# A change to a kernel

A Trainium2 kernel in raw Bass for eight cores. Each change is traced through the code before it is run; then its result is given, and at the end why.

## The inputs

From the reference program:

~~~python
kernel_name = 'mk_seq_postln_d1_jaxref_r4_db0c2b'
~~~

The reference program's inputs, by name, type and shape, before any split over the cores:

~~~text
L0_attn_hidden_states: float32 [2, 2048, 512]
L0_attn_Wq: float32 [512, 512]
L0_attn_bq: float32 [512]
L0_attn_Wk: float32 [256, 512]
L0_attn_bk: float32 [256]
L0_attn_Wv: float32 [256, 512]
L0_attn_bv: float32 [256]
L0_attn_Wo: float32 [512, 512]
L0_attn_bo: float32 [512]
L0_attn_rand_matrix: float32 [16, 32]
L0_ffn_gate_W_packed: int32 [4096, 256]
L0_ffn_gate_scales: float32 [4096, 16]
L0_ffn_up_W_packed: int32 [4096, 256]
L0_ffn_up_scales: float32 [4096, 16]
L0_ffn_down_W_packed: int32 [512, 2048]
L0_ffn_down_scales: float32 [512, 128]
~~~

## The kernel

This version passes the check below. Parts that the changes do not touch are left out, as marked.

~~~python
from contextlib import ExitStack
import concourse.bass as bass
from concourse import mybir
ALU = mybir.AluOpType
ACT = mybir.ActivationFunctionType
AX = mybir.AxisListType
F32 = mybir.dt.float32
F16 = mybir.dt.float16
I32 = mybir.dt.int32
U16 = mybir.dt.uint16
U8 = mybir.dt.uint8
F8 = mybir.dt.float8e5
P = 128
CORES = 8
HID = 512
HEADS = 16
KV_HEADS = 8
GROUP = HEADS // KV_HEADS
D = HID // HEADS
E = D // 2
BATCH = 2
SEQ = 2048
TOKENS = BATCH * SEQ
MLP = 4096
TB = TOKENS // CORES
QUARTERS = SEQ // TB
TT = TB // P
KT = HID // P
KVW = KV_HEADS * D
QKV = HID + 2 * KVW
HALF_HEADS = HEADS // 2
HALF_ROWS = TB // 2
QK_JOBS = (KVW + HID) // P
JOBS_OF = (range(0, 4), range(4, 6))
NORM_HEADS = KV_HEADS + HEADS
FIRST_HEADS = KV_HEADS + HALF_HEADS
UNITS = 2 * TT
CH = 512
CHUNKS = MLP // CH
NT = CH // P
UC = 512
UNIT_KINDS = (("hidden", 0), ("hidden", 1), ("hidden", 2), ("down", 0), ("hidden", 3), ("down", 1))
UPC = len(UNIT_KINDS)
ALL_UNITS = CHUNKS * UPC
UW = 2 * UC
WBUF = UPC * 2 * UW
HALVES = ((0, 0), (0, 1), (1, 0))
W_SCALE = 256.0
X1_SCALE = 1024.0
FFN_SCALE = 256.0
INTER_SCALE = 0.25
G_SCALE = X1_SCALE * FFN_SCALE
FP4_BITS = 2.0 ** 14
LN_EPS = 1e-5
NORM_EPS = 1e-6
TWO_PI = 6.283185307179586
HALF_TURN = 3.1415925
ROUND = 1.5 * 2.0 ** 23
GELU_C = 0.7978845608028654
GELU_A = 0.044715
RSQRT_SEED = float(0x5F3759DF - (2 << 23) - (1 << 31))
WARM_UPS = 10
PAIRS = HALF_HEADS * KV_HEADS
SCORE_SCALE = -2.0 * GROUP / D
SCORE_SHIFT = GROUP * E / D / SCORE_SCALE
O_SCALE = 8.0
ATT_SCALE = SCORE_SCALE / (O_SCALE * W_SCALE)
C_IDENT = 0
C_ONES4 = C_IDENT + P
ONES_AT = FIRST_HEADS - 4
C_SIGN = C_ONES4 + 2 * FIRST_HEADS - 4
C_BIAS = C_SIGN + 1
C_END = C_BIAS + QK_JOBS
S_SUM, S_MEAN, S_SQUARES, S_VAR, S_ROOT, S_STEP, S_DEV, S_VAR64, S_SHIFT, S_EPS, S_END = range(0, 44, 4)
BOTH = ((0, HALF_ROWS), (HALF_ROWS, TB))
HALF_TURNS_FROM = 0
TURNS = ([(0, nt, lo, hi) for lo, hi in BOTH for nt in range(NT)] +
# ... lines 78 to 80 left out
LAST = len(TURNS)
def downs_before(turn):
    return sum((hi - lo) // P for _, _, lo, hi in TURNS[:max(turn, 0)])
def last_turn(chunk, row=None):
    return max(t for t, (c, _, lo, hi) in enumerate(TURNS) if c == chunk and (row is None or lo <= row < hi))
def turn_that_held(turn):
    _, nt, lo, hi = TURNS[turn]
    return max((t for t in range(turn) if TURNS[t][1] == nt and TURNS[t][2] < hi and lo < TURNS[t][3]), default=-1)
def unit_of(chunk, kind, n):
    return chunk * UPC + UNIT_KINDS.index((kind, n))
def units_of_turn(turn):
    return UNIT_PLAN.get(turn, ())
class Own:
    def __init__(self, eng, sem):
        self.eng, self.sem, self.n = eng, sem, 0
    def tick(self, ins):
        ins.then_inc(self.sem, 1)
        self.n += 1
    def wait(self, but=0):
        self.eng.wait_ge(self.sem, self.n - but)
    def done(self, ins):
        self.tick(ins)
        self.wait()
def build(nc, xblk, x_rows, wqkv_d, wo_d, r_d, consts_d, bv_d, bo_d, table_d, codes_d, scales_d, out):
    with ExitStack() as ctx:
        def sb(name, cols, dt=F32):
            return ctx.enter_context(nc.sbuf_tensor(name, [P, cols], dt))
        def sem(name):
            return ctx.enter_context(nc.semaphore(name))
        def carve(t, off, cols, dt=F32):
            size = 2 if t.dtype == F16 else 4
            nbytes = cols * (2 if dt in (F16, U16) else 4)
            v = t[:, off // size:(off + nbytes) // size]
            return v if t.dtype == dt else v.bitcast(dt)
        WCOLS = QKV // 2
        PART = KT * WCOLS
        ZA = sb("zone_a", HALF_HEADS * KV_HEADS * TT * D)
        ZB = sb("zone_b", QK_JOBS * 3 * TB)
        ZC = sb("zone_c", 2 * 2 * PART, F16)
        ZD = sb("zone_d", 4 * HALF_HEADS * KV_HEADS * E)
        W0 = sb("weights_0", WBUF, F16)
        XT = sb("x_transposed", 2 * KT * TB, F16)
        WO = sb("wo_rows", KT * HID)
        XROWS = sb("rows", TT * HID)
        TAB = sb("rotary_table", 2 * TB)
        ANG = sb("angles", 512 + TT * KV_HEADS * E + HALF_HEADS * E)
        V = sb("values", TT * KVW)
        OT = sb("o_transposed", 2 * KT * P)
        CODES = sb("code_ring", 2 * UC, I32)
        SCL = sb("scale_ring", 2 * UC)
        C8 = sb("codes8", 2 * UC, U8)
        BITS = sb("fp4_bits", 2 * UW, U8)
        SIGN = sb("fp4_sign", UW, U8)
# ... lines 134 to 137 left out
        MISC = sb("misc", sum(n for _, n in misc_cols))
# ... lines 139 to 148 left out
        score = part_of["score"].rearrange("p (u n) -> p u n", u=UNITS)
# ... lines 150 to 161 left out
        dif = ZD[:, :].rearrange("p (u n) -> p u n", u=4)
# ... lines 163 to 174 left out
        def heads_of(half):
            return 4 * len(JOBS_OF[half])
        def unit_weights(u, half):
            base = ((u % UPC) * 2 + half) * UW
            return weights[(u // UPC) % 3][:, base:base + UW]
        def hidden_weight(c, m, kt, half, nt):
            base = (kt % 2) * UC + (kt // 2 * 2 + m) * P
            return unit_weights(unit_of(c, "hidden", nt), half)[:, base:base + P]
        def down_weight(c, nt, half):
            return unit_weights(unit_of(c, "down", nt // 2), half)[:, (nt % 2) * UC:(nt % 2 + 1) * UC]
        def two(t, n, cols):
            return t[:, (n % 2) * cols:(n % 2 + 1) * cols]
        def by_nibble(v):
            return v.rearrange("p (n c) -> p n c", n=2)
        bank = [ctx.enter_context(nc.psum_tensor(f"bank{b}", [P, 512], F32))[:, :] for b in range(8)]
# ... lines 190 to 202 left out
        x_hi, x_lo = sem("x_hi"), sem("x_lo")
        wqkv_hi, wqkv_lo = sem("wqkv_hi"), sem("wqkv_lo")
        prepared = sem("prepared")
        job_ready, rotated = sem("job_ready"), sem("rotated")
        value_ready, value_used = sem("value_ready"), sem("value_used")
        squared = sem("squared")
        norm_summed, norm_ready, norm_turned = sem("norm_summed"), sem("norm_ready"), sem("norm_turned")
        norm_used = sem("norm_inverted")
        feat_ready, feat_used = sem("feat_ready"), sem("feat_used")
        dif_ready, dif_ready_pool, dif_used = sem("dif_ready"), sem("dif_ready_pool"), sem("dif_used")
        pool_angles_ready = sem("pool_angles_ready")
        sin_ready, sin2_ready = sem("sin_ready"), sem("sin2_ready")
        score_ready = sem("score_ready")
        prod_ready, prod_ready_pool = sem("prod_ready"), sem("prod_ready_pool")
        sum_ready = sem("sum_ready")
        ot_hi, ot_kept, ot_lo, ot_lo_pool = sem("ot_hi"), sem("ot_kept"), sem("ot_lo"), sem("ot_lo_pool")
        wo_scaled, wo_hi, wo_lo = sem("wo_scaled"), sem("wo_hi"), sem("wo_lo")
        att_ready, x1_ready, tr_ready = sem("att_ready"), sem("x1_ready"), sem("tr_ready")
        x1_hi, x1_lo = sem("x1_hi"), sem("x1_lo")
        c8_ready, w32_ready = sem("c8_ready"), sem("w32_ready")
        weight_hi, weight_lo = sem("weight_hi"), sem("weight_lo")
        gate_ready, up_ready = sem("gate_ready"), sem("up_ready")
        gate_squared, z_ready, tanh_ready = sem("gate_squared"), sem("z_ready"), sem("tanh_ready")
        inter_ready, inter_hi, inter_lo = sem("inter_ready"), sem("inter_hi"), sem("inter_lo")
        down_ready = sem("down_ready")
        mean_ready, spread_ready = sem("mean_ready"), sem("spread_ready")
        deviation_ready, x1_shift_ready = sem("deviation_ready"), sem("x1_shift_ready")
        shift_ready, out_ready, out_shifted = sem("shift_ready"), sem("out_ready"), sem("out_shifted")
        out_written = sem("out_written")
        own_sem, own_dq_sem = sem("vector_own"), sem("vector_own_dequant")
        block = ctx.enter_context(nc.Block())
        def ge(eng, semaphore, value):
            if value > 0:
                eng.wait_ge(semaphore, value)
        def stat_of(base, of_rows):
            return stat[:, base + of_rows.start:base + of_rows.stop]
        def raw_score(u):
            if u in POOL_UNITS:
                return score[:, u, :]
            at = DVE_UNITS.index(u)
            return score_bank[:, at * PAIRS:(at + 1) * PAIRS]
        def product_operands(n):
            rt, tt = divmod(n, TT)
            half, quarter = divmod(rt, 2)
            shape = [P, HALF_HEADS // 2, KV_HEADS, D]
            heads = slice(quarter * (HALF_HEADS // 2), (quarter + 1) * (HALF_HEADS // 2))
            return (prod[half][:, heads, :, tt, :],
                    raw_score(half * TT + tt).rearrange("p (h g) -> p h g", g=KV_HEADS)[:, heads, :].unsqueeze(3)
                    .to_broadcast(shape),
                    val[:, tt, :].rearrange("p (g d) -> p g d", d=D).unsqueeze(1).to_broadcast(shape))
        def difference_operands(u, queries):
            shape = [P, HALF_HEADS, KV_HEADS, E]
            return (dif[:, u % 4, :].rearrange("p (h g e) -> p h g e", h=HALF_HEADS, g=KV_HEADS),
                    queries.rearrange("p (h e) -> p h e", e=E).unsqueeze(2).to_broadcast(shape),
                    key_angles[:, u % TT, :].rearrange("p (g e) -> p g e", e=E).unsqueeze(1).to_broadcast(shape))
        def differences_by_vector(below):
            return below - sum(1 for u in POOL_DIFFERENCES if u < below)
        def products_by(pool, below):
            order = [n for step, n in (POOL_ORDER if pool else VECTOR_ORDER) if step == "product"]
            return max(i + 1 for i, n in enumerate(order) if n < below)
        @block.sync
        def _(sp):
            def load_weights(c, k):
                sp.dma_start(wraw[:, c, k, :], wqkv_d[c, k]).then_inc(wraw_loaded[c][k], 16)
# ... lines 267 to 272 left out
            def load_unit(u):
                ge(sp, c8_ready, u - 1)
                sp.dma_start(two(CODES, u, UC), codes_d[u]).then_inc(codes_loaded[u % 2], 16)
                ge(sp, w32_ready, u - 1)
                sp.dma_start(two(SCL, u, UC), scales_d[u]).then_inc(scales_loaded[u % 2], 16)
            load_unit(0)
# ... lines 279 to 286 left out
            for rt in range(TT):
                if rt == TT - 1:
                    sp.wait_ge(out_ready, 1)
                else:
                    sp.wait_ge(out_shifted, rt + 1)
                sp.dma_start(out[rt * P:(rt + 1) * P, :], rows[:, rt, :]).then_inc(out_written, 16)
            sp.wait_ge(out_written, 16 * TT)
        @block.gpsimd
        def _(pool):
            def x_low(k):
                pool.wait_ge(x_hi, k + 1)
                nc.gpsimd.tensor_tensor(xt[:, 1, k, :], xs[:, k, :], xt[:, 0, k, :], ALU.subtract).then_inc(x_lo, 1)
            def rows_bias(rt):
                if rt == 0:
                    pool.wait_ge(biases_loaded, 16 * 2)
                    pool.wait_ge(rows_loaded, 16)
                nc.gpsimd.tensor_tensor(rows[:, rt, :], rows[:, rt, :], bo, ALU.add).then_inc(rows_biased, 1)
            for k in range(KT):
                x_low(k)
            def product(n):
                rt, tt = divmod(n, TT)
                pool.wait_ge(score_ready, POOL_UNITS.index(rt // 2 * TT + tt) + 1)
                pool.wait_ge(value_used, tt // 2 + 1)
                to, scores, values = product_operands(n)
                nc.gpsimd.tensor_tensor(to, scores, values, ALU.mult).then_inc(prod_ready_pool, 1)
            def difference(u):
                pool.wait_ge(pool_angles_ready, 1)
                to, of_queries, of_keys = difference_operands(u, pool_queries)
                nc.gpsimd.tensor_tensor(to, of_queries, of_keys, ALU.subtract).then_inc(dif_ready_pool, 1)
            def wo_low(_):
                pool.wait_ge(wo_hi, 1)
                nc.gpsimd.tensor_tensor(wo_halves[:, 1], wo, wo_halves[:, 0], ALU.subtract).then_inc(wo_lo, 1)
            def turned_low(rt):
                pool.wait_ge(ot_kept, rt - TT // 2 + 1)
                nc.gpsimd.tensor_tensor(ot[:, rt % 2, 1, :], ot32[:, rt % 2, :], ot[:, rt % 2, 0, :],
                                        ALU.subtract).then_inc(ot_lo_pool, 1)
            steps = {"wo_low": wo_low, "turned_low": turned_low, "rows_bias": rows_bias, "product": product, "dif": difference}
            for step, n in POOL_ORDER:
                steps[step](n)
        @block.scalar
        def _(act):
            def weights_high(c, k):
                act.wait_ge(wraw_loaded[c][k], 16)
                nc.scalar.activation(wqkv[:, c, 0, k, :], wraw[:, c, k, :], ACT.Copy, scale=W_SCALE).then_inc(wqkv_hi, 1)
            def square(k):
                act.wait_ge(job_ready, k + 1)
                nc.scalar.activation(squares[:, k, :], job[k], ACT.Square, bias=biases[:, k:k + 1]).then_inc(squared, 1)
            def root(half):
                act.wait_ge(norm_summed, half + 1)
                count = heads_of(half)
                nc.scalar.activation(roots[0:count, :], norm_bank[0:count, :], ACT.Sqrt).then_inc(norm_ready, 1)
            def sine(u):
                if u in POOL_DIFFERENCES:
                    act.wait_ge(dif_ready_pool, 1)
                else:
                    act.wait_ge(dif_ready, differences_by_vector(u + 1))
                nc.scalar.activation(dif[:, u % 4, :], dif[:, u % 4, :], ACT.Sin, scale=HALF_TURN).then_inc(sin_ready, 1)
                act.wait_ge(sin_ready, u + 1)
                nc.scalar.activation(dif[:, u % 4, :], dif[:, u % 4, :], ACT.Square).then_inc(sin2_ready, 1)
            def rescore(u):
                act.wait_ge(dif_used, u + 1)
                nc.scalar.activation(score[:, u, :], score[:, u, :], ACT.Copy,
                                     bias=SCORE_SHIFT).then_inc(score_ready, 1)
            def wo_split(k):
                if k == 0:
                    act.wait_ge(wo_loaded, 16)
                    act.wait_ge(value_ready, 2)
                    act.wait_ge(job_ready, QK_JOBS)
                nc.scalar.activation(wo[:, k, :], wo[:, k, :], ACT.Copy, scale=W_SCALE).then_inc(wo_scaled, 1)
                act.wait_ge(wo_scaled, k + 1)
                last = nc.scalar.activation(wo_halves[:, 0, k, :], wo[:, k, :], ACT.Copy)
                if k == KT - 1:
                    last.then_inc(wo_hi, 1)
            def turned(rt):
                act.wait_ge(sum_ready, rt + 1)
                ge(act, att_ready, rt - 1)
                nc.scalar.activation(ot[:, rt % 2, 0, :], row_bank[rt], ACT.Copy, scale=O_SCALE).then_inc(ot_hi, 1)
                if rt >= TT // 2:
                    nc.scalar.activation(ot32[:, rt % 2, :], row_bank[rt], ACT.Copy, scale=O_SCALE).then_inc(ot_kept, 1)
            def keep_high(rt):
                act.wait_ge(tr_ready, rt + 1)
                nc.scalar.activation(xt[:, 0, :, rt * P:(rt + 1) * P], row_bank[rt].rearrange("p (k n) -> p k n", k=KT),
                                     ACT.Copy, scale=X1_SCALE).then_inc(x1_hi, 1)
            def narrow(u):
                act.wait_ge(codes_loaded[u % 2], 16 * (u // 2 + 1))
                ge(act, w32_ready, u - 1)
                nc.scalar.activation(two(C8, u, UC),
                                     two(CODES, u, UC).bitcast(U8).rearrange("p (n four) -> p n four", four=4)[:, :, 0],
                                     ACT.Copy).then_inc(c8_ready, 1)
            def weight_high(u):
                act.wait_ge(w32_ready, u + 1)
                chunk = u // UPC
                if u % UPC == 0:
                    if chunk == 1:
                        act.wait_ge(sum_ready, TT // 2)
                    elif chunk == 2:
                        act.wait_ge(sum_ready, TT)
                    elif chunk >= 3:
                        act.wait_ge(down_ready, downs_before(last_turn(chunk - 3) + 1))
                nc.scalar.activation(unit_weights(u, 0), two(W32, u, UW), ACT.Copy).then_inc(weight_hi, 1)
            def gate_square(t):
                _, _, lo, hi = TURNS[t]
                act.wait_ge(gate_ready, t + 1)
                ge(act, inter_ready, t - 1)
                nc.scalar.activation(zbuf[:, t % 2, lo:hi], gate[t % 2][:, lo:hi], ACT.Square,
                                     scale=GELU_A ** 0.5 / G_SCALE).then_inc(gate_squared, 1)
            def tanh(t):
                _, _, lo, hi = TURNS[t]
                act.wait_ge(z_ready, t + 1)
                nc.scalar.activation(zbuf[:, t % 2, lo:hi], zbuf[:, t % 2, lo:hi], ACT.Tanh,
                                     scale=GELU_C / G_SCALE).then_inc(tanh_ready, 1)
            def spread(n):
                norm, rt = divmod(n, TT)
                act.wait_ge(mean_ready, n + 1)
                nc.scalar.activation(row_bank[rt], rows[:, rt, :], ACT.Square, bias=stat[:, S_MEAN + rt:S_MEAN + rt + 1],
                                     accum_out=stat[:, S_SQUARES + rt:S_SQUARES + rt + 1]).then_inc(spread_ready, 1)
            def deviation(of_rows, norm):
                act.wait_ge(spread_ready, norm * TT + of_rows.stop)
                nc.scalar.activation(stat_of(S_DEV, of_rows), stat_of(S_SQUARES, of_rows), ACT.Sqrt,
                                     bias=stat[:, S_EPS:S_EPS + 1], scale=4.0 / HID).then_inc(deviation_ready, 1)
            def standardise_x1(rt):
                act.wait_ge(x1_shift_ready, 1)
                nc.scalar.activation(rows[:, rt, :], rows[:, rt, :], ACT.Identity, bias=stat[:, S_SHIFT + rt:S_SHIFT + rt + 1],
                                     scale=stat[:, S_ROOT + rt:S_ROOT + rt + 1]).then_inc(x1_ready, 1)
            def standardise(rt):
                act.wait_ge(shift_ready, rt // 2 + 1)
                nc.scalar.activation(rows[:, rt, :], rows[:, rt, :], ACT.Identity, bias=stat[:, S_SHIFT + rt:S_SHIFT + rt + 1],
                                     scale=stat[:, S_ROOT + rt:S_ROOT + rt + 1]).then_inc(out_shifted, 1)
            def inter_high(t):
                _, nt, lo, hi = TURNS[t]
                act.wait_ge(inter_ready, t + 1)
                ge(act, down_ready, downs_before(turn_that_held(t) + 1))
                nc.scalar.activation(inter[:, nt, 0, lo:hi], inter32[:, t % 2, lo:hi], ACT.Copy).then_inc(inter_hi, 1)
            for k in range(KT):
                act.wait_ge(x_loaded[k], 16)
                nc.scalar.activation(xt[:, 0, k, :], xs[:, k, :], ACT.Copy).then_inc(x_hi, 1)
                weights_high(0, k)
            steps = {"square": square, "root": root, "sine": sine, "rescore": rescore, "wo_split": wo_split, "turned": turned,
                     "keep_high": keep_high, "narrow": narrow, "whi": weight_high, "spread": spread, "deviation": lambda half: deviation(range(2 * half, 2 * half + 2), 0), "x1": standardise_x1,
                     "weights_high": lambda k: weights_high(1, k), "prepared": lambda _: act.wait_ge(prepared, 2)}
            for step, n in SCALAR_ORDER:
                steps[step](n)
            for t in range(LAST):
                for step, n in SCALAR_EARLY.get(t, ()):
                    steps[step](n)
                units = units_of_turn(t)
                for u in units:
                    narrow(u)
                gate_square(t)
                for u in units_of_turn(t - 1)[-1:]:
                    weight_high(u)
                tanh(t)
                for step, n in SCALAR_BETWEEN.get(t, ()):
                    steps[step](n)
                inter_high(t)
                for u in units[:-1]:
# ... lines 443 to 445 left out
            for rt in (2, 3):
                spread(TT + rt)
                deviation(range(rt, rt + 1), 1)
            standardise(2)
        @block.vector
        def _(dve):
            own = Own(dve, own_sem)
            own_dq = Own(dve, own_dq_sem)
            def weights_low(c, k):
                dve.wait_ge(wqkv_hi, c * KT + k + 1)
                nc.vector.scalar_tensor_tensor(wqkv[:, c, 1, k, :], wraw[:, c, k, :], W_SCALE, wqkv[:, c, 0, k, :],
                                               ALU.mult, ALU.subtract).then_inc(wqkv_lo, 1)
            def prepare(_):
                dve.wait_ge(constants_loaded, 16 * 2)
                nc.vector.tensor_scalar(biases, cst[:, C_BIAS:C_END], W_SCALE, None, ALU.mult).then_inc(prepared, 1)
                nc.vector.tensor_scalar(rdir[:, 4 * E:], rdir[:, 4 * E:], cst[:, C_SIGN:C_SIGN + 1], None,
                                        ALU.mult).then_inc(prepared, 1)
                dve.wait_ge(prepared, 2)
            def rotate(k):
                if k == 0:
                    dve.wait_ge(table_loaded, 16)
                dve.wait_ge(squared, k + 1)
                for c in range(2):
                    last = nc.vector.scalar_tensor_tensor(ring32[k][:, c * TB:(c + 1) * TB], job[k], biases[:, k:k + 1],
                                                          tab[:, c, :], ALU.add, ALU.mult)
                last.then_inc(rotated, 1)
            def value(pair):
                if pair == 0:
                    dve.wait_ge(biases_loaded, 16 * 2)
                dve.wait_ge(value_ready, pair + 1)
                nc.vector.scalar_tensor_tensor(
                    val[:, 2 * pair:2 * pair + 2, :], value_bank[pair].rearrange("p (t n) -> p t n", t=2), 1.0 / W_SCALE,
                    bv.unsqueeze(1).to_broadcast([P, 2, KVW]), ALU.mult, ALU.add).then_inc(value_used, 1)
            def norm_inverse(half):
                dve.wait_ge(norm_turned, half + 1)
                r = norms[half]
                own.done(nc.vector.tensor_scalar(
                    r, norm_bank[:, 0:TT * heads_of(half)].rearrange("p (t n) -> p t n", t=TT),
                    NORM_EPS * W_SCALE, TWO_PI, ALU.max, ALU.mult))
                nc.vector.reciprocal(r, r).then_inc(norm_used, 1)
            def normalise(n):
                half, tiles = (0, slice(2 * n, 2 * n + 2)) if n < 2 else (1, slice(0, TT))
                bank_ = feat[half][n % 2]
                count = tiles.stop - tiles.start
                dve.wait_ge(norm_used, half + 1)
                dve.wait_ge(feat_ready, n + 1)
                mine = ANG[:, 0:512] if half == 0 else bank_
                own.done(nc.vector.tensor_tensor(
                    mine.rearrange("p (t h e) -> p t h e", t=count, e=E),
                    bank_.rearrange("p (t h e) -> p t h e", t=count, e=E),
                    norms[half][:, tiles, :].unsqueeze(3).to_broadcast([P, count, heads_of(half), E]), ALU.mult))
                own.done(nc.vector.tensor_scalar(turns, mine, ROUND, None, ALU.add))
                if half == 0:
                    by_tile = [v.rearrange("p (t n) -> p t n", t=count) for v in (turns, mine, bank_)]
                    keys, queries = slice(0, KV_HEADS * E), slice(KV_HEADS * E, FIRST_HEADS * E)
                    own.tick(nc.vector.scalar_tensor_tensor(
                        key_angles[:, tiles, :], by_tile[0][:, :, keys], ROUND, by_tile[1][:, :, keys],
                        ALU.subtract, ALU.subtract))
                    in_bank = count - sum(1 for tt in POOL_DIFFERENCES if tt in range(tiles.start, tiles.stop))
                    own.tick(nc.vector.scalar_tensor_tensor(
                        by_tile[2][:, :in_bank, queries], by_tile[0][:, :in_bank, queries], ROUND,
                        by_tile[1][:, :in_bank, queries], ALU.subtract, ALU.subtract))
                    if in_bank < count:
                        nc.vector.scalar_tensor_tensor(
                            pool_queries, by_tile[0][:, in_bank, queries], ROUND,
                            by_tile[1][:, in_bank, queries], ALU.subtract, ALU.subtract).then_inc(pool_angles_ready, 1)
                else:
                    own.tick(nc.vector.scalar_tensor_tensor(mine, turns, ROUND, mine, ALU.subtract, ALU.subtract))
                own.wait()
            def difference(u):
                half, tt = divmod(u, TT)
                ge(dve, dif_used, u - 3)
                if half == 0:
                    queries = feat[0][tt // 2].rearrange("p (t n) -> p t n", t=2)[:, tt % 2, KV_HEADS * E:]
                else:
                    queries = feat[1][0].rearrange("p (t n) -> p t n", t=TT)[:, tt, :]
                to, of_queries, of_keys = difference_operands(u, queries)
                nc.vector.tensor_tensor(to, of_queries, of_keys, ALU.subtract).then_inc(dif_ready, 1)
            def scores(u):
                dve.wait_ge(sin2_ready, u + 1)
                if u == DVE_UNITS[0]:
                    dve.wait_ge(value_used, 2)
                nc.vector.tensor_reduce(raw_score(u), dif[:, u % 4, :].rearrange("p (n e) -> p n e", e=E),
                                        AX.X, ALU.add).then_inc(dif_used, 1)
            def product(n):
                rt, tt = divmod(n, TT)
                dve.wait_ge(dif_used, rt // 2 * TT + tt + 1)
                dve.wait_ge(value_used, tt // 2 + 1)
                to, scores, values = product_operands(n)
                nc.vector.scalar_tensor_tensor(to, scores, SCORE_SHIFT, values, ALU.add, ALU.mult).then_inc(prod_ready, 1)
            def mean(of_rows):
                nc.vector.tensor_scalar(stat_of(S_MEAN, of_rows), stat_of(S_SUM, of_rows), -1.0 / HID, None,
                                        ALU.mult).then_inc(mean_ready, len(of_rows))
            def add_to_rows(rt, psum, scale):
                own.tick(nc.vector.scalar_tensor_tensor(rows[:, rt, :], psum, scale, rows[:, rt, :], ALU.mult, ALU.add,
                                                        accum_out=stat[:, S_SUM + rt:S_SUM + rt + 1]))
            def add_attention(rt):
                dve.wait_ge(rows_biased, rt + 1)
                dve.wait_ge(att_ready, rt + 1)
                add_to_rows(rt, row_bank[rt], ATT_SCALE)
                own.wait()
                mean(range(rt, rt + 1))
            def newton_seed(of_rows, norm):
                squares_, y, t, v4 = [stat_of(base, of_rows) for base in (S_SQUARES, S_ROOT, S_STEP, S_VAR)]
                dve.wait_ge(spread_ready, norm * TT + of_rows.stop)
                own.done(nc.vector.tensor_scalar(v4, squares_, 4.0 / HID, 4.0 * LN_EPS, ALU.mult, ALU.add))
                own.tick(nc.vector.tensor_scalar(t.bitcast(I32), v4.bitcast(I32), 1, None, ALU.logical_shift_right))
                own.tick(nc.vector.tensor_scalar(stat_of(S_DEV, of_rows), squares_, 16.0 / HID, 16.0 * LN_EPS, ALU.mult, ALU.add))
                own.wait(but=1)
                own.tick(nc.vector.tensor_scalar(y.bitcast(I32), t.bitcast(I32), -1.0, RSQRT_SEED, ALU.mult, ALU.add))
                own.tick(nc.vector.tensor_scalar(stat_of(S_VAR64, of_rows), squares_, 64.0 / HID, 64.0 * LN_EPS, ALU.mult, ALU.add))
            def newton_step(of_rows, v):
                own.wait()
                for rt in of_rows:
                    y, t = stat[:, S_ROOT + rt:S_ROOT + rt + 1], stat[:, S_STEP + rt:S_STEP + rt + 1]
                    own.tick(nc.vector.tensor_scalar(t, y, y, stat[:, v + rt:v + rt + 1], ALU.mult, ALU.mult))
                for rt in of_rows:
                    y, t = stat[:, S_ROOT + rt:S_ROOT + rt + 1], stat[:, S_STEP + rt:S_STEP + rt + 1]
                    own.wait(but=len(of_rows) - 1)
                    own.tick(nc.vector.scalar_tensor_tensor(y, t, -3.0, y, ALU.add, ALU.mult))
            def inverse_root(of_rows, norm):
                newton_seed(of_rows, norm)
                for v in (S_VAR64, S_DEV, S_VAR):
                    newton_step(of_rows, v)
            def variance(of_rows, norm):
                dve.wait_ge(spread_ready, norm * TT + of_rows.stop)
                own.tick(nc.vector.tensor_scalar(stat_of(S_VAR, of_rows), stat_of(S_SQUARES, of_rows), -4.0 / HID, -4.0 * LN_EPS,
                                                 ALU.mult, ALU.add))
            def refined_root(of_rows, deviations):
                y, t, v4, dev = [stat_of(base, of_rows) for base in (S_ROOT, S_STEP, S_VAR, S_DEV)]
                dve.wait_ge(deviation_ready, deviations)
                own.done(nc.vector.reciprocal(y, dev))
                if len(of_rows) == 1:
                    own.done(nc.vector.tensor_scalar(t, y, y, v4, ALU.mult, ALU.mult))
                else:
                    own.done(nc.vector.tensor_tensor(t, y, y, ALU.mult))
                    own.done(nc.vector.tensor_tensor(t, t, v4, ALU.mult))
                own.done(nc.vector.scalar_tensor_tensor(y, t, 3.0, y, ALU.add, ALU.mult))
            def shift(of_rows):
                return nc.vector.tensor_tensor(stat_of(S_SHIFT, of_rows), stat_of(S_MEAN, of_rows), stat_of(S_ROOT, of_rows),
                                               ALU.mult)
            def standardise(rt):
                return nc.vector.tensor_scalar(rows[:, rt, :], rows[:, rt, :], stat[:, S_MEAN + rt:S_MEAN + rt + 1],
                                               stat[:, S_ROOT + rt:S_ROOT + rt + 1], ALU.add, ALU.mult)
            def first_norm(half):
                of_rows = range(2 * half, 2 * half + 2)
                if half == 0:
                    refined_root(of_rows, 1)
                    shift(of_rows).then_inc(x1_shift_ready, 1)
                else:
                    inverse_root(of_rows, 0)
                    own.wait()
                    for rt in of_rows:
                        standardise(rt).then_inc(x1_ready, 1)
            def add_ffn(of_rows):
                for rt in of_rows:
                    t = last_turn(CHUNKS - 1, rt * P)
                    dve.wait_ge(down_ready, downs_before(t) + rt - TURNS[t][2] // P + 1)
                    add_to_rows(rt, down[rt], 1.0 / (INTER_SCALE * FFN_SCALE))
                own.wait()
                mean(of_rows)
            def last_rows():
                add_ffn(range(2, 3))
                add_ffn(range(3, 4))
                variance(range(2, 3), 1)
                refined_root(range(2, 3), 2)
                shift(range(2, 3)).then_inc(shift_ready, 1)
                variance(range(3, 4), 1)
                refined_root(range(3, 4), 3)
                standardise(3).then_inc(out_ready, 1)
            def turned_low(rt):
                dve.wait_ge(ot_hi, rt + 1)
                nc.vector.scalar_tensor_tensor(ot[:, rt % 2, 1, :], row_bank[rt], O_SCALE, ot[:, rt % 2, 0, :],
                                               ALU.mult, ALU.subtract).then_inc(ot_lo, 1)
            def keep_low(rt):
                dve.wait_ge(x1_hi, rt + 1)
                nc.vector.scalar_tensor_tensor(
                    xt[:, 1, :, rt * P:(rt + 1) * P], row_bank[rt].rearrange("p (k n) -> p k n", k=KT), X1_SCALE,
                    xt[:, 0, :, rt * P:(rt + 1) * P], ALU.mult, ALU.subtract).then_inc(x1_lo, 1)
# ... lines 625 to 640 left out
            def rescale(u):
                own_dq.wait()
                dve.wait_ge(scales_loaded[u % 2], 16 * (u // 2 + 1))
                ge(dve, weight_lo, u - 1)
                nc.vector.scalar_tensor_tensor(
                    by_nibble(two(W32, u, UW)), by_nibble(two(BITS, u, UW).bitcast(F8)), FP4_BITS * FFN_SCALE,
                    two(SCL, u, UC).unsqueeze(1).to_broadcast([P, 2, UC]), ALU.mult, ALU.mult).then_inc(w32_ready, 1)
            def dequantise(u):
                decode(u)
                rescale(u)
            def weight_low(u):
                dve.wait_ge(weight_hi, u + 1)
                nc.vector.tensor_tensor(unit_weights(u, 1), two(W32, u, UW), unit_weights(u, 0),
                                        ALU.subtract).then_inc(weight_lo, 1)
            def inter_low(t):
                _, nt, lo, hi = TURNS[t]
                dve.wait_ge(inter_hi, t + 1)
                nc.vector.tensor_tensor(inter[:, nt, 1, lo:hi], inter32[:, t % 2, lo:hi], inter[:, nt, 0, lo:hi],
                                        ALU.subtract).then_inc(inter_lo, 1)
# ... lines 660 to 670 left out
            for t in range(LAST):
# ... lines 672 to 677 left out
                nc.vector.scalar_tensor_tensor(zbuf[:, b, lo:hi], zbuf[:, b, lo:hi], 1.0, gate[b][:, lo:hi],
                                               ALU.add, ALU.mult).then_inc(z_ready, 1)
                for step, n in VECTOR_BETWEEN.get(t, ()):
                    steps[step](n)
# ... lines 682 to 704 left out
        def _(pe):
            def warm_up(_):
                pe.wait_ge(zeroed, 1)
                for _ in range(WARM_UPS):
                    nc.tensor.matmul(bank[7], warm[:, 0:P], warm, start=True, stop=True)
# ... lines 710 to 747 left out
            def sum_squares(half):
                if half == 1:
                    pe.wait_ge(norm_used, 1)
                for s in JOBS_OF[half]:
                    pe.wait_ge(squared, s + 1)
                    at = C_ONES4 + ONES_AT - 4 * (s - JOBS_OF[half].start)
                    last = nc.tensor.matmul(norm_bank[0:heads_of(half), :], cst[:, at:at + heads_of(half)],
                                            squares[:, s, :], start=s == JOBS_OF[half].start,
                                            stop=s == JOBS_OF[half].stop - 1)
                last.then_inc(norm_summed, 1)
            def turn_norms(half):
                pe.wait_ge(norm_ready, half + 1)
                count = heads_of(half)
                for tt in range(TT):
                    last = nc.tensor.transpose(norm_bank[:, tt * count:(tt + 1) * count],
                                               roots[0:count, tt * P:(tt + 1) * P], ident[0:count, 0:count])
                last.then_inc(norm_turned, 1)
# ... lines 765 to 782 left out
            def sum_heads(rt):
# ... lines 784 to 788 left out
                if rt == 3:
                    pe.wait_ge(dif_ready, differences_by_vector(UNITS))
                ge(pe, prod_ready, products_by(False, (rt + 1) * TT))
                ge(pe, prod_ready_pool, products_by(True, (rt + 1) * TT))
# ... lines 793 to 813 left out
            def turn_x1(rt):
                pe.wait_ge(x1_ready, rt + 1)
                for kt in range(KT):
                    lo = (kt // 2) * 2 * P + kt % 2
                    last = nc.tensor.transpose(row_bank[rt][:, kt * P:(kt + 1) * P], rows[:, rt, lo:lo + 2 * P - 1:2], ident)
                last.then_inc(tr_ready, 1)
            def hidden(ps, m, t):
                c, nt, lo, hi = TURNS[t]
                for kt in range(KT):
                    for a, h in HALVES:
                        last = nc.tensor.matmul(ps[:, lo:hi], hidden_weight(c, m, kt, a, nt), xt[:, h, kt, lo:hi],
                                                start=(kt == 0 and a + h == 0), stop=(kt == KT - 1 and a == 1))
                return last
            def down_product(t):
                c, nt, lo, hi = TURNS[t]
                pe.wait_ge(weight_lo, unit_of(c, "down", nt // 2) + 1)
                pe.wait_ge(inter_lo, t + 1)
                for rt in range(lo // P, hi // P):
                    for a, h in HALVES:
                        last = nc.tensor.matmul(down[rt], inter[:, nt, a, rt * P:(rt + 1) * P], down_weight(c, nt, h),
                                                start=(c == 0 and nt == 0 and a + h == 0),
                                                stop=(c == CHUNKS - 1 and nt == NT - 1 and a == 1))
                    last.then_inc(down_ready, 1)
            steps = {"warm": warm_up, "heads": project_heads, "values": project_values, "norms": sum_squares, "turn_norms": turn_norms,
                     "directions": directions, "sum": sum_heads, "project_o": project_o, "turn_x1": turn_x1}
            for step, n in TENSOR_ORDER:
                steps[step](n)
            for t in range(LAST):
                for step, n in TENSOR_EARLY.get(t, ()):
                    steps[step](n)
                c, nt, lo, hi = TURNS[t]
                pe.wait_ge(weight_lo, unit_of(c, "hidden", nt) + 1)
                if nt == 0:
                    pe.wait_ge(x1_lo, hi // P)
                if t == 0:
                    pe.wait_ge(dif_ready, differences_by_vector(UNITS))
                if t == 1:
                    ge(pe, prod_ready, products_by(False, 4 * TT))
                ge(pe, inter_ready, t - 1)
                hidden(gate[t % 2], 0, t).then_inc(gate_ready, 1)
                hidden(up[t % 2], 1, t).then_inc(up_ready, 1)
                for step, n in TENSOR_BETWEEN.get(t, ()):
                    steps[step](n)
                if t >= 2:
                    down_product(t - 2)
            down_product(LAST - 2)
            down_product(LAST - 1)
POOL_TILES = (0, 1)
POOL_UNITS = tuple(u for u in range(UNITS) if u % TT in POOL_TILES)
DVE_UNITS = tuple(u for u in range(UNITS) if u % TT not in POOL_TILES)
POOL_DIFFERENCES = (3,)
POOL_ORDER = [("dif", 3), ("product", 0), ("product", 1), ("product", 4), ("product", 5), ("rows_bias", 0), ("rows_bias", 1),
              ("rows_bias", 2), ("rows_bias", 3), ("wo_low", 0), ("product", 8), ("product", 9), ("product", 12), ("product", 13), ("turned_low", 2), ("turned_low", 3)]
SCALAR_ORDER = ([("prepared", 0), ("narrow", 0), ("square", 0), ("square", 1), ("square", 2), ("square", 3),
                 ("root", 0)] + [("weights_high", k) for k in range(KT)] +
                [("whi", 0), ("sine", 0), ("sine", 1), ("sine", 2), ("rescore", 0), ("sine", 3), ("rescore", 1),
                 ("square", 4), ("square", 5), ("narrow", 1), ("root", 1)] + [("wo_split", k) for k in range(KT)] + [("sine", 4),
                 ("sine", 5), ("rescore", 4), ("turned", 0), ("sine", 6), ("rescore", 5), ("sine", 7),
                 ("turned", 1), ("narrow", 2), ("spread", 0), ("spread", 1), ("deviation", 0), ("x1", 0), ("x1", 1), ("whi", 1), ("turned", 2),
                 ("narrow", 3), ("whi", 2), ("keep_high", 0), ("keep_high", 1), ("narrow", 4), ("whi", 3),
                 ("turned", 3), ("whi", 4), ("spread", 2)])
SCALAR_EARLY = {0: [("spread", 3)]}
SCALAR_BETWEEN = {2: [("keep_high", 2), ("keep_high", 3)], LAST - 2: [("spread", 4), ("spread", 5)]}
VECTOR_ORDER = ([("weights_low_0", k) for k in range(KT)] + [("prepare", 0), ("dq", 0)] +
                [("rotate", k) for k in range(4)] + [("weights_low_1", k) for k in range(KT)] +
                [("norm_inverse", 0), ("norm", 0), ("dif", 0), ("dif", 1), ("norm", 1), ("dif", 2), ("value", 0),
                 ("scores", 0), ("scores", 1), ("value", 1), ("scores", 2), ("product", 2),
                 ("rotate", 4), ("rotate", 5), ("scores", 3), ("product", 3),
                 ("product", 6), ("product", 7), ("norm_inverse", 1),
                 ("norm", 2), ("dif", 4), ("dif", 5), ("dif", 6), ("dif", 7), ("scores", 4), ("scores", 5),
                 ("turned_low", 0), ("scores", 6), ("product", 10), ("scores", 7), ("turned_low", 1), ("product", 11), ("product", 14),
                 ("product", 15), ("add", 0), ("add", 1), ("variance", 0), ("wlo", 0), ("ln", 0), ("dq", 1), ("dq", 2),
                 ("wlo", 1), ("keep_low", 0), ("keep_low", 1), ("dq", 3), ("wlo", 2), ("dq", 4), ("wlo", 3), ("add", 2),
                 ("wlo", 4), ("add", 3)])
VECTOR_EARLY = {1: [("ln", 1)], 3: [("keep_low", 2), ("keep_low", 3)], LAST - 2: [("add_ffn", 0)], LAST - 1: [("seed", 0)],
                LAST: [("step", S_VAR), ("shift", 0), ("last_rows", 0)]}
VECTOR_BETWEEN = {LAST - 1: [("step", S_VAR64)]}
VECTOR_LATE = {LAST - 1: [("step", S_DEV)]}
TENSOR_ORDER = ([("warm", 0), ("heads", 0), ("norms", 0), ("directions", 0), ("turn_norms", 0), ("directions", 1),
                 ("directions", 2), ("directions", 3), ("values", 0), ("values", 1), ("heads", 1), ("norms", 1),
                 ("directions", 4), ("turn_norms", 1), ("sum", 0), ("sum", 1), ("project_o", 0), ("project_o", 1),
                 ("sum", 2), ("turn_x1", 0), ("turn_x1", 1), ("sum", 3), ("project_o", 2), ("project_o", 3)])
TENSOR_EARLY = {}
TENSOR_BETWEEN = {2: [("turn_x1", 2), ("turn_x1", 3)]}
FIRST_UNITS = 5
UNIT_PLAN = {}
for _turn in range(LAST):
    _next = FIRST_UNITS + sum(len(v) for v in UNIT_PLAN.values())
    _count = 2 if _turn >= 2 * NT and _turn % 2 == 0 else 0 if _turn in (1, 2) else 1
    UNIT_PLAN[_turn] = tuple(range(_next, min(_next + _count, ALL_UNITS)))
ROW_SHAPE = (BATCH, TT, HEADS // TT, QUARTERS, SEQ // HEADS // QUARTERS, HID)
def by_token(a):
    n = a.shape[-1]
    return a.reshape(-1, TB // 16, 4, TT, n).transpose(0, 3, 2, 1, 4).reshape(-1, TB, n)
def host_constants():
    import numpy as np
    c = np.zeros((P, C_END), np.float32)
    c[:, C_IDENT:C_IDENT + P] = np.eye(P, dtype=np.float32)
# ... lines 912 to 914 left out
    inv = np.float32(1.0) / np.power(np.float32(10000.0), np.arange(0, D, 2, dtype=np.float32) / np.float32(D))
    freqs = np.arange(SEQ, dtype=np.float32)[:, None] * inv.astype(np.float32)[None, :]
    emb = by_token(np.concatenate([freqs, freqs], axis=-1).astype(np.float64))
    tab = np.stack([np.cos(emb), np.sin(emb)]).astype(np.float32)
    tab = np.tile(tab.transpose(1, 3, 0, 2), (1, 4, 1, 1)).reshape(QUARTERS, P, 2 * TB)
    return c, tab
def kernel(**inputs):
# ... lines 922 to 929 left out
    rt = a["attn_rand_matrix"].T
# ... lines 931 to 963 left out
    args = [nc.dram_tensor(k, in_maps[0][k].shape, mybir.dt.from_np(in_maps[0][k].dtype), kind="ExternalInput").ap()
            for k in names]
    out = nc.dram_tensor("out", (TB, HID), F32, kind="ExternalOutput").ap()
# ... lines 967 to 972 left out
~~~

## The check

Each version is built for the chip and then run in the instruction-level simulator with its race detector on. The run must end, and the outputs must be finite and agree with the reference within bounds. A version can fail by a data race, a semaphore race, a deadlock, NaN or inf, wrong values, a read of memory that it has not written, or a refusal by the build. The simulator fills memory that was never written with NaN and refuses most reads of bytes that still belong to an earlier tile.

## Change 1, to the kernel above

~~~diff
--- before.py
+++ after.py
@@ -209,7 +209,8 @@
         norm_summed, norm_ready, norm_turned = sem("norm_summed"), sem("norm_ready"), sem("norm_turned")
         norm_used = sem("norm_inverted")
         feat_ready, feat_used = sem("feat_ready"), sem("feat_used")
-        dif_ready, dif_ready_pool, dif_used = sem("dif_ready"), sem("dif_ready_pool"), sem("dif_used")
+        dif_ready, dif_ready_pool = sem("dif_ready"), sem("dif_ready_pool")
+        dif_used, dif_used_pool = sem("dif_used"), sem("dif_used_pool")
         pool_angles_ready = sem("pool_angles_ready")
         sin_ready, sin2_ready = sem("sin_ready"), sem("sin2_ready")
         score_ready = sem("score_ready")
@@ -229,6 +230,7 @@
         deviation_ready, x1_shift_ready = sem("deviation_ready"), sem("x1_shift_ready")
         shift_ready, out_ready, out_shifted = sem("shift_ready"), sem("out_ready"), sem("out_shifted")
         out_written = sem("out_written")
+        pool_scores_sem = sem("pool_own_scores")
         own_sem, own_dq_sem = sem("vector_own"), sem("vector_own_dequant")
         block = ctx.enter_context(nc.Block())
         def ge(eng, semaphore, value):
@@ -236,6 +238,11 @@
                 eng.wait_ge(semaphore, value)
         def stat_of(base, of_rows):
             return stat[:, base + of_rows.start:base + of_rows.stop]
+        def wait_scores(eng, u):
+            if u in POOL_UNITS:
+                eng.wait_ge(dif_used_pool, POOL_UNITS.index(u) + 1)
+            else:
+                eng.wait_ge(dif_used, DVE_UNITS.index(u) + 1)
         def raw_score(u):
             if u in POOL_UNITS:
                 return score[:, u, :]
@@ -303,6 +310,17 @@
                 nc.gpsimd.tensor_tensor(rows[:, rt, :], rows[:, rt, :], bo, ALU.add).then_inc(rows_biased, 1)
             for k in range(KT):
                 x_low(k)
+            own_scores = Own(pool, pool_scores_sem)
+            def scores(u):
+                pool.wait_ge(sin2_ready, u + 1)
+                terms, span = dif[:, u % 4, :].rearrange("p (n e) -> p n e", e=E), E // 2
+                while span > 1:
+                    own_scores.done(nc.gpsimd.tensor_tensor(terms[:, :, 0:span], terms[:, :, 0:span], terms[:, :, span:2 * span],
+                                                            ALU.add))
+                    span //= 2
+                nc.gpsimd.tensor_tensor(score[:, u, :], terms[:, :, 0], terms[:, :, 1], ALU.add).then_inc(dif_used_pool, 1)
+                pool.wait_ge(dif_used_pool, POOL_UNITS.index(u) + 1)
+                nc.gpsimd.tensor_scalar(score[:, u, :], score[:, u, :], SCORE_SHIFT, None, ALU.add).then_inc(score_ready, 1)
             def product(n):
                 rt, tt = divmod(n, TT)
                 pool.wait_ge(score_ready, POOL_UNITS.index(rt // 2 * TT + tt) + 1)
@@ -320,7 +338,7 @@
                 pool.wait_ge(ot_kept, rt - TT // 2 + 1)
                 nc.gpsimd.tensor_tensor(ot[:, rt % 2, 1, :], ot32[:, rt % 2, :], ot[:, rt % 2, 0, :],
                                         ALU.subtract).then_inc(ot_lo_pool, 1)
-            steps = {"wo_low": wo_low, "turned_low": turned_low, "rows_bias": rows_bias, "product": product, "dif": difference}
+            steps = {"wo_low": wo_low, "turned_low": turned_low, "rows_bias": rows_bias, "scores": scores, "product": product, "dif": difference}
             for step, n in POOL_ORDER:
                 steps[step](n)
         @block.scalar
@@ -343,10 +361,6 @@
                 nc.scalar.activation(dif[:, u % 4, :], dif[:, u % 4, :], ACT.Sin, scale=HALF_TURN).then_inc(sin_ready, 1)
                 act.wait_ge(sin_ready, u + 1)
                 nc.scalar.activation(dif[:, u % 4, :], dif[:, u % 4, :], ACT.Square).then_inc(sin2_ready, 1)
-            def rescore(u):
-                act.wait_ge(dif_used, u + 1)
-                nc.scalar.activation(score[:, u, :], score[:, u, :], ACT.Copy,
-                                     bias=SCORE_SHIFT).then_inc(score_ready, 1)
             def wo_split(k):
                 if k == 0:
                     act.wait_ge(wo_loaded, 16)
@@ -421,7 +435,7 @@
                 act.wait_ge(x_loaded[k], 16)
                 nc.scalar.activation(xt[:, 0, k, :], xs[:, k, :], ACT.Copy).then_inc(x_hi, 1)
                 weights_high(0, k)
-            steps = {"square": square, "root": root, "sine": sine, "rescore": rescore, "wo_split": wo_split, "turned": turned,
+            steps = {"square": square, "root": root, "sine": sine, "wo_split": wo_split, "turned": turned,
                      "keep_high": keep_high, "narrow": narrow, "whi": weight_high, "spread": spread, "deviation": lambda half: deviation(range(2 * half, 2 * half + 2), 0), "x1": standardise_x1,
                      "weights_high": lambda k: weights_high(1, k), "prepared": lambda _: act.wait_ge(prepared, 2)}
             for step, n in SCALAR_ORDER:
@@ -514,7 +528,8 @@
                 own.wait()
             def difference(u):
                 half, tt = divmod(u, TT)
-                ge(dve, dif_used, u - 3)
+                if u >= 4:
+                    wait_scores(dve, u - 4)
                 if half == 0:
                     queries = feat[0][tt // 2].rearrange("p (t n) -> p t n", t=2)[:, tt % 2, KV_HEADS * E:]
                 else:
@@ -529,7 +544,7 @@
                                         AX.X, ALU.add).then_inc(dif_used, 1)
             def product(n):
                 rt, tt = divmod(n, TT)
-                dve.wait_ge(dif_used, rt // 2 * TT + tt + 1)
+                wait_scores(dve, rt // 2 * TT + tt)
                 dve.wait_ge(value_used, tt // 2 + 1)
                 to, scores, values = product_operands(n)
                 nc.vector.scalar_tensor_tensor(to, scores, SCORE_SHIFT, values, ALU.add, ALU.mult).then_inc(prod_ready, 1)
@@ -862,29 +877,28 @@
 POOL_UNITS = tuple(u for u in range(UNITS) if u % TT in POOL_TILES)
 DVE_UNITS = tuple(u for u in range(UNITS) if u % TT not in POOL_TILES)
 POOL_DIFFERENCES = (3,)
-POOL_ORDER = [("dif", 3), ("product", 0), ("product", 1), ("product", 4), ("product", 5), ("rows_bias", 0), ("rows_bias", 1),
-              ("rows_bias", 2), ("rows_bias", 3), ("wo_low", 0), ("product", 8), ("product", 9), ("product", 12), ("product", 13), ("turned_low", 2), ("turned_low", 3)]
+POOL_ORDER = [("dif", 3), ("scores", 0), ("product", 0), ("scores", 1), ("product", 1), ("product", 4), ("product", 5), ("rows_bias", 0), ("rows_bias", 1),
+              ("rows_bias", 2), ("rows_bias", 3), ("wo_low", 0), ("scores", 4), ("product", 8), ("scores", 5), ("product", 9), ("product", 12), ("product", 13), ("turned_low", 2), ("turned_low", 3)]
 SCALAR_ORDER = ([("prepared", 0), ("narrow", 0), ("square", 0), ("square", 1), ("square", 2), ("square", 3),
                  ("root", 0)] + [("weights_high", k) for k in range(KT)] +
-                [("whi", 0), ("sine", 0), ("sine", 1), ("sine", 2), ("rescore", 0), ("sine", 3), ("rescore", 1),
+                [("whi", 0), ("sine", 0), ("sine", 1), ("sine", 2), ("sine", 3),
                  ("square", 4), ("square", 5), ("narrow", 1), ("root", 1)] + [("wo_split", k) for k in range(KT)] + [("sine", 4),
-                 ("sine", 5), ("rescore", 4), ("turned", 0), ("sine", 6), ("rescore", 5), ("sine", 7),
-                 ("turned", 1), ("narrow", 2), ("spread", 0), ("spread", 1), ("deviation", 0), ("x1", 0), ("x1", 1), ("whi", 1), ("turned", 2),
-                 ("narrow", 3), ("whi", 2), ("keep_high", 0), ("keep_high", 1), ("narrow", 4), ("whi", 3),
-                 ("turned", 3), ("whi", 4), ("spread", 2)])
+                 ("sine", 5), ("turned", 0), ("sine", 6), ("sine", 7),
+                 ("turned", 1), ("narrow", 2), ("spread", 0), ("spread", 1), ("deviation", 0), ("x1", 0), ("x1", 1), ("whi", 1),
+                 ("turned", 2), ("keep_high", 0), ("keep_high", 1), ("narrow", 3), ("whi", 2), ("turned", 3),
+                 ("whi", 3), ("spread", 2)])
 SCALAR_EARLY = {0: [("spread", 3)]}
 SCALAR_BETWEEN = {2: [("keep_high", 2), ("keep_high", 3)], LAST - 2: [("spread", 4), ("spread", 5)]}
 VECTOR_ORDER = ([("weights_low_0", k) for k in range(KT)] + [("prepare", 0), ("dq", 0)] +
                 [("rotate", k) for k in range(4)] + [("weights_low_1", k) for k in range(KT)] +
                 [("norm_inverse", 0), ("norm", 0), ("dif", 0), ("dif", 1), ("norm", 1), ("dif", 2), ("value", 0),
-                 ("scores", 0), ("scores", 1), ("value", 1), ("scores", 2), ("product", 2),
+                 ("value", 1), ("scores", 2), ("product", 2),
                  ("rotate", 4), ("rotate", 5), ("scores", 3), ("product", 3),
                  ("product", 6), ("product", 7), ("norm_inverse", 1),
-                 ("norm", 2), ("dif", 4), ("dif", 5), ("dif", 6), ("dif", 7), ("scores", 4), ("scores", 5),
+                 ("norm", 2), ("dif", 4), ("dif", 5), ("dif", 6), ("dif", 7),
                  ("turned_low", 0), ("scores", 6), ("product", 10), ("scores", 7), ("turned_low", 1), ("product", 11), ("product", 14),
-                 ("product", 15), ("add", 0), ("add", 1), ("variance", 0), ("wlo", 0), ("ln", 0), ("dq", 1), ("dq", 2),
-                 ("wlo", 1), ("keep_low", 0), ("keep_low", 1), ("dq", 3), ("wlo", 2), ("dq", 4), ("wlo", 3), ("add", 2),
-                 ("wlo", 4), ("add", 3)])
+                 ("product", 15), ("add", 0), ("add", 1), ("wlo", 0), ("variance", 0), ("ln", 0), ("dq", 1), ("dq", 2),
+                 ("wlo", 1), ("keep_low", 0), ("keep_low", 1), ("dq", 3), ("wlo", 2), ("add", 2), ("wlo", 3), ("add", 3)])
 VECTOR_EARLY = {1: [("ln", 1)], 3: [("keep_low", 2), ("keep_low", 3)], LAST - 2: [("add_ffn", 0)], LAST - 1: [("seed", 0)],
                 LAST: [("step", S_VAR), ("shift", 0), ("last_rows", 0)]}
 VECTOR_BETWEEN = {LAST - 1: [("step", S_VAR64)]}
@@ -895,11 +909,11 @@
                  ("sum", 2), ("turn_x1", 0), ("turn_x1", 1), ("sum", 3), ("project_o", 2), ("project_o", 3)])
 TENSOR_EARLY = {}
 TENSOR_BETWEEN = {2: [("turn_x1", 2), ("turn_x1", 3)]}
-FIRST_UNITS = 5
+FIRST_UNITS = 4
 UNIT_PLAN = {}
 for _turn in range(LAST):
     _next = FIRST_UNITS + sum(len(v) for v in UNIT_PLAN.values())
-    _count = 2 if _turn >= 2 * NT and _turn % 2 == 0 else 0 if _turn in (1, 2) else 1
+    _count = 2 if _turn >= 2 * NT and _turn % 2 == 0 else 0 if _turn == 1 else 1
     UNIT_PLAN[_turn] = tuple(range(_next, min(_next + _count, ALL_UNITS)))
 ROW_SHAPE = (BATCH, TT, HEADS // TT, QUARTERS, SEQ // HEADS // QUARTERS, HID)
 def by_token(a):
~~~

### Trace

1. The hunks in order.
   - Semaphores: `dif_used_pool` and `pool_own_scores` are added.
   - `wait_scores` is added. It picks `dif_used_pool` for units of `POOL_UNITS` and `dif_used` for units of `DVE_UNITS`.
   - GpSimd gains `scores(u)`, which touches `dif[:, u % 4, :]` and `score[:, u, :]`. Its steps table gains an entry.
   - ScalarE loses `rescore` and its table entry.
   - VectorE `difference` and `product` wait through `wait_scores`.
   - `POOL_ORDER` gains scores 0, 1, 4, 5. `SCALAR_ORDER` loses the rescores, and narrow 4 and whi 4 leave it. `VECTOR_ORDER` loses scores 0, 1, 4, 5, dq 4 and wlo 4, and some steps move.
   - `FIRST_UNITS` goes from 5 to 4, and turn 2 now takes one unit.

2. Arithmetic of the tree. `D` = 512/16 = 32, so `E` = 16 and `span` starts at 8. The loop `while span > 1` runs with 8, 4, 2: columns 0:8 += 8:16, 0:4 += 4:8, 0:2 += 2:4. The last instruction adds column 0 and column 1 into `score[:, u, :]`. All 16 terms are summed. `terms` is [128, 64, 16], matching 1024 columns of a slot, and `terms[:, :, 0]` is [128, 64], matching `PAIRS` = 64. The output of each add equals its first input exactly and is disjoint from the second.

3. Are the chained adds ordered on GpSimd? The Trainium skill's GPSIMD page warns that consecutive Pool instructions are not a barrier between Q7 cores. Each tree add of the loop goes through `own_scores.done`, which increments and waits for the full count. After unit 0 the count is 3, after unit 1 it is 6, after unit 5 it is 12. The last add is followed by `pool.wait_ge(dif_used_pool, POOL_UNITS.index(u) + 1)`, and only then does the in-place `tensor_scalar` run. `product` waits on `score_ready`. Every read-after-write has a wait on the producing instruction.

4. Operands. `dif` is a view of `ZD`, an SBUF tensor. `score` comes from `part_of["score"]`; its line is partly left out, but the GpSimd product already reads `raw_score(u)` from it for these units, so it is reachable there. No PSUM operand is added to GpSimd. An fp32 add with an immediate is ordinary elementwise work. The value is sum + `SCORE_SHIFT`, which is what the removed `Copy` with bias gave.

5. Counts of `POOL_UNITS` = (0, 1, 4, 5) and `DVE_UNITS` = (2, 3, 6, 7). GpSimd issues scores 0, 1, 4, 5, so `dif_used_pool` and `score_ready` reach 1, 2, 3, 4 in that order. VectorE issues scores 2, 3, 6, 7, so `dif_used` reaches 1 to 4. Product 2 waits `dif_used` >= 1, product 3 waits 2, product 6 waits 1 and product 7 waits 2. Products 10 and 14 (unit 6) wait 3; products 11 and 15 (unit 7) wait 4. Each follows its scores step in `VECTOR_ORDER`. On GpSimd product 0 waits `score_ready` 1, product 1 waits 2, product 8 waits 3, product 9 waits 4, each after its own scores step. Each of these semaphores has one incrementing engine.

6. Slot reuse in the four-slot `dif` ring.
   - `difference(4)` overwrites slot 0 after `dif_used_pool` >= 1. That increment is on the final add, the last access of slot 0, and the earlier adds were waited for.
   - `difference(5)` waits for 2, `difference(6)` for `dif_used` 1, and `difference(7)` for `dif_used` 2.
   - Scores on GpSimd read after `sin2_ready` >= u + 1, and ScalarE squares units 0 to 7 in order, each after `sin_ready`. For unit 4 `sine` waits `dif_ready` >= 4 (units 0, 1, 2, 4).

   The ring is ordered both ways.

7. Does the removal of `rescore` drop an order that ScalarE needed? The wait that goes is on `dif_used`. The next ScalarE writes have their own: `square` on `job_ready`, `root` on `norm_summed`, `wo_split` on `value_ready` and `job_ready`, `turned` on `sum_ready` and `att_ready`. Sine on slot 0 for unit 4 comes after the VectorE difference, which itself waited for GpSimd. Closed by those waits.

8. Does GpSimd write `prod[1]` too early at product 8? Previously it learned of VectorE through scores 4; now through `sin2_ready` 5, thus through difference 4. That difference follows `norm(2)`, which ends in `own.wait()` and has waited `feat_ready` 3 and `norm_used` 2. TensorE had therefore finished the second group's directions. Differences 5, 6 and 7 may still run, but they read `key_angles` and a PSUM bank and write `ZD`. The placement of `prod` is in left-out lines. The printed `ANG` and `ZD` are tensors of their own, and `weight_high` frees the product regions by `sum_ready` alone, which fits regions apart from them.

9. Is there a cycle at the start? GpSimd: dif 3 waits for `pool_angles_ready` (norm 1), scores 0 for sine 0, and product 0 for `value_used` 1. VectorE reaches value 0 and value 1 without any GpSimd scores. It first needs GpSimd at dif 4, for scores 0. Dif 5 needs scores 1, after product 0, whose value wait was met. `wo_low` precedes scores 4 and needs `wo_hi`; ScalarE does `wo_split` before sine 4, needing `wo_loaded` and TensorE jobs and values. No loop.

10. The reordered tail. ScalarE: spread 0, 1, deviation 0, x1 0, 1, whi 1, turned 2, keep_high 0, 1, narrow 3, whi 2, turned 3, whi 3, spread 2. VectorE: add 0, 1, wlo 0, variance 0, ln 0, dq 1, 2, wlo 1, keep_low 0, 1, dq 3, wlo 2, add 2, wlo 3, add 3.
    - wlo 0 needs whi 0, which is early. dq 1 needs narrow 1 and dq 2 needs narrow 2, both before spread 0.
    - whi 1 needs `w32_ready` 2, from dq 1 after ln 0.
    - wlo 1 needs whi 1, keep_low needs keep_high, and keep_high needs turn_x1 after sum 2.
    - add 2 needs project_o 2 through turned 2 and sum 3; sum 3 needs all products and differences.
    - wlo 3 needs whi 3, behind turned 3, which needs `sum_ready` 4 and `att_ready` 2. spread 2 needs add 2's mean.

    All resolve.

11. The unit plan. Old: turn 0 took 5, turns 1 and 2 took none, turn 3 took 6. New: turn 0 takes 4, turn 2 takes 5, turn 3 takes 6, and from there the plans agree up to unit 47. Unit 4 is hidden 3. ScalarE issues whi 4 in turn 1, after `gate_square(1)`, and TensorE needs `weight_lo` 5 at turn 3. Unit 5 is down 1. whi 5 comes in turn 3 after `gate_square(3)`, which needs only hidden(3); TensorE first needs it in `down_product(2)`, at t = 4 after hidden(4). Unit 3 (down 0) is complete before the loop, for `down_product(0)` at t = 2. Is narrow 4 blocked? It needs `w32_ready` 3, met. Rescale of 4 needs `weight_lo` 3, and of 5 needs 4; both come from the order list. The loop's VectorE weight steps are partly left out, but they are driven by the same plan.

12. Other waits on the changed counts. Printed TensorE waits use `dif_ready`, `prod_ready` and `prod_ready_pool`. `products_by` gives the same lists as before, since the product order is unchanged in both lists. The left-out lines of `directions`, `project_values` and `sum_heads` are not judged. SBUF is unchanged, and two semaphores are added.

13. No printed line yields a fault. The riskiest new access is the in-place tree on `dif[:, 0, :]` beside VectorE's `difference(4)`. It is closed by `wait_scores(dve, u - 4)` on an increment carried by the last tree add. The forecast is that the version passes; the remaining doubt lies in the left-out memory layout and loop lines.

Verdict before the run: it passes the check (chance of passing: 88 in 100).

### Result

The version passed the check. It also gave the right result on a Trainium2 chip.

## Why change 1 passed

A near version failed with a data race:

~~~text
RaceCondition: Single-core race (core 0)
READ(code_ring) without proper synchronization with prior op WRITE(code_ring) that updates codes_loaded_0 to 64, but this READ only waited on codes_loaded_0 >= 48. The prior op is SDMA packets on HWDGE queue of SP (qSPDynamicHW) engines 0,1,2,3,4,5,6,7,8,9,10,11,12,13,14,15 (#31 on engine 0).
Prior Instruction I-92 :  SP DMACopy wait:S[c8_ready]>=5 out=[dt.int32@code_ring_set:[[1024, 128], [1, 512]]] in=[dt.int32@codes_set+393216:[[512, 128], [1, 512]]] queue=qSPDynamicHW mode=Copy oob_is_err=True cce_op=AluOpType.bypass single_packet=False ant_dge_precooked=True  update:S[codes_loaded_0]+=16
[cut]
~~~

From that version to this one:

~~~diff
--- before.py
+++ after.py
@@ -886,5 +886,5 @@
                  ("sine", 5), ("turned", 0), ("sine", 6), ("sine", 7),
                  ("turned", 1), ("narrow", 2), ("spread", 0), ("spread", 1), ("deviation", 0), ("x1", 0), ("x1", 1), ("whi", 1),
-                 ("turned", 2), ("keep_high", 0), ("keep_high", 1), ("narrow", 3), ("whi", 2), ("turned", 3), ("narrow", 4),
+                 ("turned", 2), ("keep_high", 0), ("keep_high", 1), ("narrow", 3), ("whi", 2), ("turned", 3),
                  ("whi", 3), ("spread", 2)])
 SCALAR_EARLY = {0: [("spread", 3)]}
~~~

The place where it could most easily have broken is the hand-over of unit 4 from the fixed order to the turn plan. `FIRST_UNITS = 4` gives turn 0 unit 4, so the loop issues `narrow(4)`. The new `SCALAR_ORDER` ends its narrows at `("narrow", 3)`, so each unit is narrowed once. `c8_ready` reaches 5 only on the last read of unit 4's codes.

That count frees the slot: `load_unit(6)` runs `ge(sp, c8_ready, u - 1)`, which is 5, before its DMA into `code_ring` slot 0.

The near version kept `("narrow", 4)` in the list as well. The first `narrow(4)` brought `c8_ready` to 5 and released the load of unit 6. The message shows it: `S[c8_ready]>=5`, offset 393216 = 6 × 128 × 512, update to 64. The second `narrow(4)`, the likely reader, waited only for 16 × (4 // 2 + 1) = 48, so nothing ordered its read against that write.

The deciding rule comes from the code: `c8_ready` counts narrows and stands for the unit number only if each unit is narrowed once. On the Pool side, `own_scores.done` and the wait on `dif_used_pool` order the tree; the Trainium skill's GPSIMD page asks for such a wait where an instruction reads partitions that another core wrote.

The trace in hindsight. The forecast was right. Step 11 decided it: turn 0 takes unit 4, and step 1 had noted that narrow 4 leaves `SCALAR_ORDER`. Together they give one narrow per unit. The trace never followed `c8_ready` into `load_unit(6)`, so the risk that the near version met was closed only in part.

Two sentences of the trace are false, without effect on the forecast. Step 9 says that VectorE first needs GpSimd at dif 4. It already does at `scores(3)`, which waits for `sin2_ready` 4, while `sine(3)` waits for `dif_ready_pool` from GpSimd's dif 3. That dif waits only for norm 1, which VectorE has issued by then, so there is still no loop. Step 2 says that the output of each add equals its first input; that holds for the three loop adds, while the last add writes `score`.

Step 8 rested on a guess about where `prod` lies, step 11 on left-out VectorE loop lines, and step 12 set `directions`, `project_values` and `sum_heads` aside. The simulator pass settles these for the checker. The chip run gave right values, which agrees with them but does not prove each order.

To carry over. When a step moves from a hand-written order list to a generated per-turn plan, count that each unit's step is issued exactly once. Then check every ring wait that uses its semaphore count as a unit number, such as `ge(sp, c8_ready, u - 1)`.
